# A change to a kernel

A Trainium2 kernel in raw Bass. Each change is traced through the code before it is run; then its result is given, and at the end why.

## The inputs

From the reference program:

~~~python
kernel_name = 'mk_flamingo_gated_d1_seqx_r8_0d9f3b'
~~~

The reference program's inputs, by name, type and shape:

~~~text
x: float32 [16, 64, 256]
ctx_2048: float32 [16, 64, 256]
g_xattn: float32 [1]
g_ffn: float32 [1]
L0_xattn_wq: float32 [256, 2048]
L0_xattn_wk: float32 [256, 512]
L0_xattn_wv: float32 [256, 512]
L0_xattn_wo: float32 [2048, 256]
L0_xattn_wk_ctx: float32 [256, 512]
L0_xattn_wv_ctx: float32 [256, 512]
L0_xattn_q_norm_w: float32 [128]
L0_xattn_k_norm_w: float32 [128]
L0_ffn_gate_w: float32 [256, 768]
L0_ffn_up_w: float32 [256, 768]
L0_ffn_down_w: float32 [768, 256]
L0_ffn_gate_scale: float32 [768]
L0_ffn_up_scale: float32 [768]
L0_ffn_down_scale: float32 [256]
~~~

## The kernel

This version passes the check below. Parts that the changes do not touch are left out, as marked.

~~~python
import math
from contextlib import ExitStack
import numpy as np
import concourse.bass as bass
from concourse import mybir
BATCHES, LEN, HID = 16, 64, 256
HEADS, GROUPS, DIM = 16, 4, 128
FF = 768
P = 128
TILES = BATCHES // 2
STEPS = TILES * GROUPS
HPG = HEADS // GROUPS
GW = HPG * DIM
KC = HID // P
FC = FF // P
HALF = DIM // 2
LN_EPS = 1e-5
RMS_EPS = 1e-6
MASKED = -1e30
FF_IN_SCALE = 64.0
E4M3_MIN_NORMAL = 2.0 ** -6
E4M3_ROUNDER = 1.5 * 2.0 ** 20
E4M3_OVERFLOW = 2.0 ** 120 / 460.0 * 256.0
EXPONENT_BITS = 0x7F800000
C_COS, C_SIN, C_MASK, C_ID, C_ALL = 0, DIM, 2 * DIM, 2 * DIM + LEN, 2 * DIM + LEN + P
KV_KINDS = ("k_ctx", "k_self", "v_ctx", "v_self")
CHUNKS = [("kv", 0), ("kv", 1), ("kv", 2), ("q", 0), ("kv", 3), ("q", 1), ("q", 2), ("gate", 0), ("o", 0),
          ("q", 3), ("gate", 1), ("o", 1), ("o", 2), ("up", 0), ("o", 3), ("up", 1), ("down", 0), ("down", 1)]
FF_CHUNKS = [c for c in CHUNKS if c[0] in ("gate", "up", "down")]
SPLIT_AT = {-5: [("kv", 0)], -4: [("kv", 1), ("kv", 2)], -3: [("q", 0)], -2: [("kv", 3)], -1: [("q", 1)],
            0: [("q", 2), ("o", 0)], 1: [("q", 3), ("o", 1)], 2: [("o", 2)], 3: [("o", 3)]}
SPLIT_ORDER = [c for at in sorted(SPLIT_AT) for c in SPLIT_AT[at] if c[0] != "o"]
ROUND_AT = {0: 0, 1: 1, 3: 2, 5: 3, 6: 4, 7: 5}
RING = 4
CHUNK_COLS = 1024
FIRST_STEP, LAST_STEP = -6, STEPS + 7
def build(nc, x, ctx_in, g_xattn, g_ffn, wq, wk, wv, wo, wk_ctx, wv_ctx, q_norm_w, k_norm_w,
# ... lines 38 to 40 left out
    ALU, ACT, AX = mybir.AluOpType, mybir.ActivationFunctionType, mybir.AxisListType
    with ExitStack() as stack:
        def sb(name, shape, dt=f32):
            return stack.enter_context(nc.sbuf_tensor(name, shape, dt))
        def bank(name):
            return stack.enter_context(nc.psum_tensor(name, [P, 512], f32))
        def sem(name):
            return stack.enter_context(nc.semaphore(name))
# ... lines 49 to 53 left out
        rope = sb("rope", [P, 4, DIM])
# ... lines 55 to 59 left out
        tanh_scale = sb("tanh_scale", [P, FC])
# ... lines 61 to 74 left out
        v_hi = sb("v_hi", [P, 2, 2, GW], f32r)
        v_lo = sb("v_lo", [P, 2, 2, GW], f32r)
        q_rot = sb("q_rot", [P, HPG, DIM])
        q_sin = sb("q_sin", [P, HPG, DIM])
        qt = sb("qt", [P, 2, HPG, LEN])
# ... lines 80 to 85 left out
        ot_hi = sb("ot_hi", [P, HPG, P], f32r)
# ... lines 87 to 93 left out
        row_sum = sb("row_sum", [P, 4])
        row_inv = sb("row_inv", [P, 4])
        k_ssq = sb("k_ssq", [P, HPG])
# ... lines 97 to 114 left out
        ps_t, ps_q, ps_s, ps_o, ps_f, ps_k, ps_y, ps_p = (
            bank(n) for n in ("ps_transposed", "ps_q", "ps_scores", "ps_attn", "ps_ff", "ps_kv", "ps_y", "ps_probs"))
# ... lines 117 to 122 left out
        tables_ready = sem("tables_ready")
        gates_ready = sem("gates_ready")
        scales_turned, scales_copied, scales_ready = sem("scales_turned"), sem("scales_copied"), sem("scales_ready")
# ... lines 126 to 132 left out
        kv_made = {kind: sem(f"{kind}_made") for kind in KV_KINDS}
        kc_squared, kc_var_ready, kc_inv_ready, kc_ready, kc_turned, kc_stored = (
            sem(n) for n in ("kc_squared", "kc_var_ready", "kc_inv_ready", "kc_ready", "kc_turned", "kc_stored"))
        ks_squared, ks_var_ready, ks_inv_ready, ks_roped, ks_added, ks_ready, ks_turned, ks_stored = (
            sem(n) for n in ("ks_squared", "ks_var_ready", "ks_inv_ready", "ks_roped", "ks_added", "ks_ready",
                             "ks_turned", "ks_stored"))
        vc_hi_ready, vc_lo_ready, vs_hi_ready, vs_lo_ready = (
            sem(n) for n in ("vc_hi_ready", "vc_lo_ready", "vs_hi_ready", "vs_lo_ready"))
# ... lines 141 to 143 left out
        ff_made, tanh_ready, gated_ready, fuse_ready, fuse_hi_ready, fuse_lo_ready = (
            sem(n) for n in ("ff_made", "tanh_ready", "gated_ready", "fuse_ready", "fuse_hi_ready", "fuse_lo_ready"))
        down_made, down_scaled, result_ready = sem("down_made"), sem("down_scaled"), sem("result_ready")
        q_made, q_squared, q_cos_ready, q_sin_ready, q_rot_ready, ssq_moved, q_scale_ready, q_turned, qt_ready = (
            sem(n) for n in ("q_made", "q_squared", "q_cos_ready", "q_sin_ready", "q_rot_ready", "ssq_moved",
                             "q_scale_ready", "q_turned", "qt_ready"))
        scores_made, max_ready, bias_ready, exp_ready, inv_ready, probs_ready, probs_turned, pt_hi_ready, pt_lo_ready = (
            sem(n) for n in ("scores_made", "max_ready", "bias_ready", "exp_ready", "inv_ready", "probs_ready",
                             "probs_turned", "pt_hi_ready", "pt_lo_ready"))
        attn_made, ot_hi_ready, ot_lo_ready, y_made = (
            sem(n) for n in ("attn_made", "ot_hi_ready", "ot_lo_ready", "y_made"))
        def step(u, k):
            return u * (2 * GROUPS) + k
        def tile(u, m):
            return u * 2 + m
        def is_step(u, k):
            return not isinstance(u, int) or 0 <= step(u, k) < STEPS
        def is_tile(u, m):
            return not isinstance(u, int) or 0 <= tile(u, m) < TILES
        def run_steps(eng, one_step):
            for k in range(FIRST_STEP, 2 * GROUPS):
                one_step(0, k)
            with eng.Fori(1, TILES // 2 - 1) as u:
                for k in range(2 * GROUPS):
                    one_step(u, k)
            last = TILES // 2 - 1
            for k in range(LAST_STEP - step(last, 0)):
                one_step(last, k)
        def at_step(u, k):
            return step(u, k) if isinstance(u, int) else None
        def kv_bank(u, m, j):
            return (ps_k, ps_f, ps_o, ps_p)[j] if first_tile(u, m) else ps_k
        def ff_bank(u, m, piece):
            return {0: ps_f, 1: ps_k, 2: ps_s, None: ps_q}[piece] if last_tile(u, m) else ps_f
        def piece_at(m, j):
            return {2: (0, m - 1), 3: (1, m - 1), 0: (2, m - 2), 1: (None, m - 2)}[j]
        def piece_before(m, j):
            return piece_at(m, j - 1) if j else piece_at(m - 1, GROUPS - 1)
        def tanh_part(u, m, piece):
            if last_tile(u, m) and piece:
                return probs[:, 2 * piece - 2:2 * piece, :]
            return tanh_g[:, :, :]
        def fuse_part(u, m, piece):
            if last_tile(u, m) and piece:
                return k_cos[:, 2 * piece - 2:2 * piece, :]
            return fuse[:, :, :]
        def first_tile(u, m):
            return isinstance(u, int) and tile(u, m) == 0
        def last_tile(u, m):
            return isinstance(u, int) and tile(u, m) == TILES - 1
        def four(ap):
            return ap[:, :].rearrange("p (h d) -> p h d", h=4)
        def rotated(ap):
            return ap.rearrange("p h (f j) -> p h f j", f=2)[:, :, ::-1, :]
        def halves(ap):
            return ap.rearrange("p h (f j) -> p h f j", f=2)
        def over_heads(row):
            return row.unsqueeze(1).broadcast_to([P, HPG, DIM])
        def staged(n, cols):
            return stage[:, n % RING, 0:cols]
# ... lines 204 to 264 left out
            def load_context(u, m):
                sp.wait_ge(xc_turned, tile(u, m) + 1)
                sp.dma_start(ctx_sb[:, m, :].unsqueeze(1), ctx_rows[:, bass.ds(tile(u, m + 2), 1), :])\
                  .then_inc(ctx_in_sem[m], 16)
            def store_tile(u, m):
                sp.wait_ge(result_ready, tile(u, m) + 1)
                for r in range(2):
                    sp.dma_start(out_by_half[1 - r][:, bass.ds(tile(u, m), 1), :],
                                 x1[r * LEN:(r + 1) * LEN, m % 2, :].unsqueeze(1)).then_inc(x1_free[m % 2], 16)
# ... lines 274 to 292 left out
            def three_passes(dst, lhs, rhs, terms):
                n, passes = 0, [(0, 0), (0, 1), (1, 0)]
                for i in range(terms):
                    for a, b in passes:
                        last = nc.tensor.matmul(dst, lhs(a, i), rhs(b, i), start=(n == 0),
                                                stop=(n == 3 * terms - 1))
                        n += 1
                return last
            def turn(dst, srcs):
                for i, src in enumerate(srcs):
                    last = nc.tensor.matmul(dst[:, i * P:(i + 1) * P], src, ident, start=True, stop=True,
                                            is_transpose=True)
                return last
# ... lines 306 to 324 left out
            def turn_context_keys(u, k):
                m, j = divmod(k, GROUPS)
                if j == 1 and is_tile(u, m + 1):
                    pe.wait_ge(kc_ready, tile(u, m + 1) + 1)
                    turn(ps_t, [kn[:, h, :] for h in range(GROUPS)]).then_inc(kc_turned, 1)
# ... lines 330 to 474 left out
        def _(act):
            def weight_hi(kind, i):
                n = CHUNKS.index((kind, i))
                act.wait_ge(chunk_in[n], 16)
                dst = {"kv": w_kv, "q": w_q, "o": w_o}[kind][0]
                nc.scalar.activation(dst[:, i].rearrange("p c n -> p (c n)"), staged(n, CHUNK_COLS), ACT.Copy)\
                    .then_inc(wo_hi_ready if kind == "o" else w_hi_ready, 1)
            def split_weights(u, k):
                for kind, i in SPLIT_AT.get(at_step(u, k), ()):
                    weight_hi(kind, i)
            def square_heads(src, dst):
                for h in range(HPG):
                    last = nc.scalar.activation(squares[:, h, :], src[:, h * DIM:(h + 1) * DIM], ACT.Square,
                                                accum_out=dst[:, h:h + 1])
                return last
            def fuse_high(u, k):
                m, j = divmod(k, GROUPS)
                piece, ff_m = piece_before(m, j)
                if is_tile(u, ff_m) and piece is not None:
                    act.wait_ge(fuse_ready, tile(u, ff_m) * 3 + piece + 1)
                    nc.scalar.activation(fuse_hi[:, 2 * piece:2 * piece + 2, :], fuse_part(u, ff_m, piece), ACT.Copy)\
                        .then_inc(fuse_hi_ready, 1)
            def one_step(u, k):
                m, j = divmod(k, GROUPS)
                par, nxt = m % 2, (m + 1) % 2
                if is_step(u, k - 2):
                    act.wait_ge(attn_made, step(u, k - 2) + 1)
                    nc.scalar.activation(ot_hi[:, :, :].rearrange("p h (r l) -> p r h l", r=2),
                                         ps_o[:, :].rearrange("p (r h l) -> p r h l", r=2, h=HPG), ACT.Copy)\
                        .then_inc(ot_hi_ready, 1)
                if is_step(u, k):
                    act.wait_ge(q_turned, step(u, k) + 1)
                    nc.scalar.activation(qt[:, :, :, :], ps_t[:, :].rearrange("p (h r l) -> p r h l", h=HPG, r=2),
                                         ACT.Copy).then_inc(qt_ready, 1)
                if at_step(u, k) == -1:
                    split_weights(u, k)
                if j == 1 and is_tile(u, m + 1):
                    t1 = tile(u, m + 1)
                    act.wait_ge(kv_made["k_ctx"], t1 + 1)
                    if is_step(u, k):
                        act.wait_ge(q_squared, step(u, k) + 1)
                    if isinstance(u, int) and t1 == 0:
                        act.wait_ge(tables_ready, 6)
                    if is_tile(u, m):
                        act.wait_ge(ks_var_ready, t1)
                    square_heads(kv_bank(u, m + 1, 0), k_ssq).then_inc(kc_squared, 1)
                piece, ff_m = piece_before(m, j)
                if is_tile(u, ff_m) and piece is not None:
                    act.wait_ge(ff_made, tile(u, ff_m) * 3 + piece + 1)
                    if isinstance(u, int) and tile(u, ff_m) == 0 and piece == 0:
                        act.wait_ge(scales_ready, 2)
                    for i in range(2):
                        c = 2 * piece + i
                        last = nc.scalar.activation(tanh_part(u, ff_m, piece)[:, i, :], ff_bank(u, ff_m, piece)[:, i * P:(i + 1) * P], ACT.Tanh,
                                                    scale=tanh_scale[:, c:c + 1])
                    last.then_inc(tanh_ready, 1)
                if j == 3 and is_tile(u, m + 1):
                    act.wait_ge(kv_made["v_ctx"], tile(u, m + 1) + 1)
                    for c in range(2):
                        last = nc.scalar.activation(v_hi[c * LEN:(c + 1) * LEN, nxt, 1 - c, :],
                                                    kv_bank(u, m + 1, 2)[c * LEN:(c + 1) * LEN, :], ACT.Copy)
                    last.then_inc(vc_hi_ready, 1)
                if j == 0 and is_tile(u, m):
                    act.wait_ge(kv_made["v_self"], tile(u, m) + 1)
                    for r in range(2):
                        last = nc.scalar.activation(v_hi[r * LEN:(r + 1) * LEN, par, r, :],
                                                    kv_bank(u, m, 3)[r * LEN:(r + 1) * LEN, :], ACT.Copy)
                    last.then_inc(vs_hi_ready, 1)
                if is_step(u, k + 1):
                    act.wait_ge(q_made, step(u, k + 1) + 1)
                    if is_step(u, k):
                        act.wait_ge(ssq_moved, step(u, k) + 1)
                    if j == 1 and is_tile(u, m + 1):
                        act.wait_ge(kc_squared, tile(u, m + 1) + 1)
                    if j == 3 and is_tile(u, m + 1):
                        act.wait_ge(ks_squared, tile(u, m + 1) + 1)
                    square_heads(ps_q, ssq).then_inc(q_squared, 1)
                after_last = isinstance(u, int) and step(u, k) >= STEPS
                if not after_last:
                    fuse_high(u, k)
                if j == 0 and is_tile(u, m + 1):
                    act.wait_ge(xc_turned, tile(u, m + 1) + 1)
                    nc.scalar.activation(xt[0][:, nxt, :, :], four(ps_t), ACT.Copy).then_inc(xt_hi_ready, 1)
                if j == 2 and is_tile(u, m - 1):
                    act.wait_ge(x2_turned, tile(u, m - 1) + 1)
                    nc.scalar.activation(x2t[0][:, :, :].rearrange("p c n -> p (c n)"), ps_t[:, 0:HID], ACT.Copy)\
                        .then_inc(x2_hi_ready, 1)
                if j == 3 and is_tile(u, m + 1):
                    act.wait_ge(ks_turned, tile(u, m + 1) + 1)
                    nc.scalar.activation(kt[:, nxt, :, 0:4:3, :],
                                         ps_t[:, :].rearrange("p (g c m) -> p g c m", g=GROUPS, c=2), ACT.Copy)\
# ... lines 566 to 568 left out
                if j == 2 and is_tile(u, m + 1):
                    t1 = tile(u, m + 1)
                    act.wait_ge(ks_roped, t1 + 1)
                    act.wait_ge(kc_var_ready, t1 + 1)
                    act.wait_ge(q_squared if is_step(u, k + 1) else kc_squared,
                                step(u, k + 1) + 1 if is_step(u, k + 1) else t1 + 1)
                    square_heads(kv_bank(u, m + 1, 1), k_ssq).then_inc(ks_squared, 1)
                if is_step(u, k - 1):
                    act.wait_ge(probs_turned, step(u, k - 1) + 1)
                    nc.scalar.activation(pt_hi[:, :], ps_p[:, :], ACT.Copy).then_inc(pt_hi_ready, 1)
                if after_last:
                    fuse_high(u, k)
                if j == 1 and is_tile(u, m + 1):
                    act.wait_ge(kc_turned, tile(u, m + 1) + 1)
                    nc.scalar.activation(kt[:, nxt, :, 2:0:-1, :],
                                         ps_t[:, :].rearrange("p (g c m) -> p g c m", g=GROUPS, c=2), ACT.Copy,
                                         scale=k_w_col[:, 0:1]).then_inc(kc_stored, 1)
                if is_step(u, k):
                    act.wait_ge(bias_ready, step(u, k) + 1)
                    for i in range(4):
                        last = nc.scalar.activation(probs[:, i, :], ps_s[:, i * P:(i + 1) * P], ACT.Exp,
                                                    bias=exp_bias[:, i:i + 1], scale=q_scale[:, k % 2, i:i + 1],
                                                    accum_out=row_sum[:, i:i + 1])
                    last.then_inc(exp_ready, 1)
                if isinstance(u, int) and step(u, k) >= 0:
                    split_weights(u, k)
                if at_step(u, k) == -1:
                    act.wait_ge(late_in, 16 * 5)
                    nc.scalar.activation(tanh_gates[:, :], gates[:, :], ACT.Tanh).then_inc(gates_ready, 1)
            run_steps(act, one_step)
        @block.vector
        def _(dve):
            def as_f32(ap):
                return ap.bitcast(f32)
            def weight_lo(kind, i):
                n = CHUNKS.index((kind, i))
                dve.wait_ge(w_hi_ready, SPLIT_ORDER.index((kind, i)) + 1)
                hi, lo = {"kv": w_kv, "q": w_q}[kind]
                nc.vector.tensor_tensor(lo[:, i].rearrange("p c n -> p (c n)"), staged(n, CHUNK_COLS),
                                        as_f32(hi[:, i].rearrange("p c n -> p (c n)")), ALU.subtract)\
                    .then_inc(w_lo_ready, 1)
            def rounding_constant(i):
                n = CHUNKS.index(FF_CHUNKS[i])
                dve.wait_ge(chunk_in[n], 16)
                if i:
                    dve.wait_ge(quant_done, i)
                nc.vector.tensor_scalar(quant_m[:, :].bitcast(u32), staged(n, FF).bitcast(u32), EXPONENT_BITS, None,
                                        ALU.bitwise_and).then_inc(quant_exp, 1)
                dve.wait_ge(quant_exp, i + 1)
                nc.vector.tensor_scalar(quant_m[:, :], quant_m[:, :], E4M3_MIN_NORMAL, E4M3_ROUNDER,
                                        ALU.max, ALU.mult).then_inc(quant_round, 1)
            def round_weights(i):
                n = CHUNKS.index(FF_CHUNKS[i])
                dve.wait_ge(quant_round, i + 1)
                nc.vector.tensor_tensor(staged(n, FF), staged(n, FF), quant_m[:, :], ALU.add).then_inc(quant_sum, 1)
                dve.wait_ge(quant_sum, i + 1)
                nc.vector.tensor_tensor(staged(n, FF), staged(n, FF), quant_m[:, :], ALU.subtract)\
                    .then_inc(quant_diff, 1)
            def out_of_range(i):
                n = CHUNKS.index(FF_CHUNKS[i])
                dve.wait_ge(quant_diff, i + 1)
                nc.vector.tensor_scalar(quant_m[:, :], staged(n, FF), E4M3_OVERFLOW, 0.0, ALU.mult, ALU.mult)\
                    .then_inc(quant_nan, 1)
            def tables():
                dve.wait_ge(const_in, 16)
                nc.vector.tensor_copy(mask[:, :], const[:, C_MASK:C_MASK + LEN]).then_inc(tables_ready, 1)
                nc.vector.tensor_copy(ident_bf[:, :], ident).then_inc(tables_ready, 1)
                dve.wait_ge(small_in, 16 * 7)
                for n in range(4):
                    col = C_COS if n % 2 == 0 else C_SIN
                    nc.vector.tensor_tensor(rope[:, n, :], const[:, col:col + DIM], rope[:, n, :], ALU.mult)\
                        .then_inc(tables_ready, 1)
            def scales():
                dve.wait_ge(scales_turned, 1)
                nc.vector.tensor_copy(ff_scales[:, :, :].rearrange("p a c -> p (a c)"), ps_y[:, 0:2 * FC])\
                    .then_inc(scales_copied, 1)
                dve.wait_ge(scales_copied, 1)
                nc.vector.tensor_scalar(tanh_scale[:, :], ff_scales[:, 0, :], 0.5 / FF_IN_SCALE, None, ALU.mult)\
                    .then_inc(scales_ready, 1)
                nc.vector.scalar_tensor_tensor(fuse_scale[:, :], ff_scales[:, 0, :], 0.5 / FF_IN_SCALE ** 2,
                                               ff_scales[:, 1, :], ALU.mult, ALU.mult).then_inc(scales_ready, 1)
            def down_row_scale():
                dve.wait_ge(gates_ready, 1)
                nc.vector.tensor_scalar(down_rows[:, :], down_rows[:, :], tanh_gates[:, 1:2], None, ALU.mult)\
                    .then_inc(scales_ready, 1)
            def x_tile(u, m):
                if isinstance(u, int):
                    return x_sb[:, tile(u, m), :]
                return x_sb[:, bass.ds(tile(u, m), 1), :].rearrange("p a n -> p (a n)")
            def one_step(u, k):
                m, j = divmod(k, GROUPS)
                par, nxt = m % 2, (m + 1) % 2
                if is_step(u, k - 2):
                    dve.wait_ge(ot_hi_ready, step(u, k - 2) + 1)
                    nc.vector.tensor_tensor(ot_lo[:, :, :].rearrange("p h (r l) -> p r h l", r=2),
                                            ps_o[:, :].rearrange("p (r h l) -> p r h l", r=2, h=HPG),
                                            as_f32(ot_hi[:, :, :]).rearrange("p h (r l) -> p r h l", r=2), ALU.subtract)\
                        .then_inc(ot_lo_ready, 1)
                if j == 2 and is_tile(u, m - 1):
                    dve.wait_ge(x2_inv_ready, tile(u, m - 1) + 1)
                    if is_tile(u, m + 1):
                        dve.wait_ge(xc_turned, tile(u, m + 1) + 1)
                    nc.vector.tensor_scalar(x2n[:, :], x1[:, nxt, :], x2_mean[:, 0:1], x2_inv[:, 0:1],
                                            ALU.subtract, ALU.mult).then_inc(x2_ready, 1)
                if j == 3 and is_tile(u, m + 2):
                    dve.wait_ge(ln_inv_ready, tile(u, m + 2) + 1)
# ... lines 675 to 678 left out
                    nc.vector.tensor_scalar(xn[:, :], x_tile(u, m + 2), ln_mean[:, 0:1], ln_inv[:, 0:1],
                                            ALU.subtract, ALU.mult).then_inc(xn_ready, 1)
                if j == 1 and is_tile(u, m + 1):
                    t1 = tile(u, m + 1)
# ... lines 683 to 710 left out
                if j == 2 and is_tile(u, m + 1):
                    t1 = tile(u, m + 1)
                    dve.wait_ge(kv_made["k_self"], t1 + 1)
                    dve.wait_ge(kc_turned, t1 + 1)
                    nc.vector.tensor_tensor(k_cos[:, :, :], four(kv_bank(u, m + 1, 1)), over_heads(rope[:, 2, :]), ALU.mult)
                    nc.vector.tensor_tensor(halves(k_sin[:, :, :]), rotated(four(kv_bank(u, m + 1, 1))),
                                            halves(over_heads(rope[:, 3, :])), ALU.mult).then_inc(ks_roped, 1)
                if j == 3 and is_tile(u, m + 1):
                    dve.wait_ge(vc_hi_ready, tile(u, m + 1) + 1)
                    for c in range(2):
                        rows = slice(c * LEN, (c + 1) * LEN)
                        last = nc.vector.tensor_tensor(v_lo[rows, nxt, 1 - c, :], kv_bank(u, m + 1, 2)[rows, :],
                                                       as_f32(v_hi[rows, nxt, 1 - c, :]), ALU.subtract)
                    last.then_inc(vc_lo_ready, 1)
                if j == 0 and is_tile(u, m):
                    dve.wait_ge(vs_hi_ready, tile(u, m) + 1)
                    for r in range(2):
                        rows = slice(r * LEN, (r + 1) * LEN)
                        last = nc.vector.tensor_tensor(v_lo[rows, par, r, :], kv_bank(u, m, 3)[rows, :],
                                                       as_f32(v_hi[rows, par, r, :]), ALU.subtract)
                    last.then_inc(vs_lo_ready, 1)
                if j == 1 and is_tile(u, m + 1):
                    dve.wait_ge(kc_inv_ready, tile(u, m + 1) + 1)
                    if is_tile(u, m):
                        dve.wait_ge(ks_turned, tile(u, m) + 1)
                    nc.vector.tensor_tensor(kn[:, :, :], four(kv_bank(u, m + 1, 0)), k_inv[:, :].unsqueeze(2).broadcast_to([P, HPG, DIM]),
                                            ALU.mult).then_inc(kc_ready, 1)
                if is_step(u, k + 1):
                    dve.wait_ge(q_squared, step(u, k + 1) + 1)
                    if is_step(u, k):
                        dve.wait_ge(q_turned, step(u, k) + 1)
                    nc.vector.tensor_tensor(q_rot[:, :, :], four(ps_q), over_heads(rope[:, 0, :]), ALU.mult)\
                        .then_inc(q_cos_ready, 1)
                    if is_step(u, k):
                        dve.wait_ge(q_rot_ready, step(u, k) + 1)
                    nc.vector.tensor_tensor(halves(q_sin[:, :, :]), rotated(four(ps_q)), halves(over_heads(rope[:, 1, :])),
                                            ALU.mult).then_inc(q_sin_ready, 1)
                if j == 2 and is_tile(u, m - 1):
                    dve.wait_ge(x2_hi_ready, tile(u, m - 1) + 1)
                    nc.vector.tensor_tensor(x2t[1][:, :, :].rearrange("p c n -> p (c n)"), ps_t[:, 0:HID],
# ... lines 751 to 756 left out
                if j == 2 and is_tile(u, m + 1):
                    dve.wait_ge(ks_squared, tile(u, m + 1) + 1)
                    dve.wait_ge(kc_inv_ready, tile(u, m + 1) + 1)
                    nc.vector.tensor_scalar(k_var[:, :], k_ssq[:, :], 1.0 / DIM, RMS_EPS, ALU.mult, ALU.add)\
# ... lines 761 to 789 left out
                if is_step(u, k + 1):
                    if is_step(u, k):
                        dve.wait_ge(q_scale_ready, step(u, k) + 1)
                    for r in range(2):
                        for hh in range(2):
                            last = nc.vector.tensor_scalar(ssq_rows[hh * LEN:(hh + 1) * LEN, 2 * r:2 * r + 2],
                                                           ssq[r * LEN:(r + 1) * LEN, hh::2], DIM * RMS_EPS, None,
                                                           ALU.add)
                    last.then_inc(ssq_moved, 1)
                if j == 2 and is_tile(u, m + 2):
                    nc.vector.bn_aggr(ln_mean[:, :], ln_stats[:, :]).then_inc(ln_averaged, 1)
                    dve.wait_ge(ln_averaged, ln_count)
                    if is_tile(u, m + 1):
                        dve.wait_ge(ln_inv_ready, ln_count - 1)
                    nc.vector.tensor_scalar(ln_var[:, :], ln_mean[:, 1:2], LN_EPS, None, ALU.add).then_inc(ln_var_ready, 1)
                if j == 1 and is_tile(u, m - 1):
                    nc.vector.bn_aggr(x2_mean[:, :], x2_stats[:, :]).then_inc(x2_averaged, 1)
                    dve.wait_ge(x2_averaged, count)
                    if is_tile(u, m - 2):
                        dve.wait_ge(x2_inv_ready, count - 1)
                    nc.vector.tensor_scalar(x2_var[:, :], x2_mean[:, 1:2], LN_EPS, FF_IN_SCALE ** -2, ALU.add, ALU.mult)\
                        .then_inc(x2_var_ready, 1)
                if at_step(u, k) in ROUND_AT:
                    rounding_constant(ROUND_AT[step(u, k)])
                if at_step(u, k) == -GROUPS:
                    tables()
                if at_step(u, k) == -1:
                    scales()
                for kind, i in SPLIT_AT.get(at_step(u, k), ()):
                    if kind != "o":
                        weight_lo(kind, i)
                if isinstance(u, int) and step(u, k) == 0:
                    down_row_scale()
                if at_step(u, k) in ROUND_AT:
                    round_weights(ROUND_AT[step(u, k)])
                if is_step(u, k):
                    dve.wait_ge(exp_ready, step(u, k) + 1)
                    nc.vector.reciprocal(row_inv[:, :], row_sum[:, :]).then_inc(inv_ready, 1)
                if at_step(u, k) in ROUND_AT:
                    out_of_range(ROUND_AT[step(u, k)])
            run_steps(dve, one_step)
        @block.gpsimd
        def _(pool):
            def inverse_root(dst, src):
                return nc.gpsimd.tensor_tensor(dst, src, minus_half[:, 0:src.shape[1]], ALU.pow)
            def wo_lo(g):
                n = CHUNKS.index(("o", g))
                pool.wait_ge(wo_hi_ready, g + 1)
                nc.gpsimd.tensor_tensor(w_o[1][:, g].rearrange("p h n -> p (h n)"), staged(n, CHUNK_COLS),
                                        w_o[0][:, g].rearrange("p h n -> p (h n)").bitcast(f32), ALU.subtract)\
                    .then_inc(wo_lo_ready, 1)
            def quantize_store(i):
                kind, c = FF_CHUNKS[i]
                pool.wait_ge(quant_nan, i + 1)
                if kind == "down":
                    dst = w_down[:, c * (FC // 2):(c + 1) * (FC // 2), :].rearrange("p c n -> p (c n)")
                else:
                    dst = w_ff[:, ("gate", "up").index(kind), c, :]
                nc.gpsimd.tensor_tensor(dst, staged(CHUNKS.index(FF_CHUNKS[i]), FF), quant_m[:, :], ALU.add)\
                    .then_inc(quant_done, 1)
            def one_step(u, k):
# ... lines 851 to 863 left out
                if is_tile(u, ff_m) and piece is not None:
# ... lines 865 to 867 left out
                    nc.gpsimd.tensor_tensor(fuse_lo[:, 2 * piece:2 * piece + 2, :], fuse_part(u, ff_m, piece), hi.bitcast(f32),
                                            ALU.subtract).then_inc(fuse_lo_ready, 1)
                if is_tile(u, ff_m) and piece is None:
                    pool.wait_ge(down_scaled, tile(u, ff_m) + 1)
# ... lines 872 to 878 left out
                if is_step(u, k + 1):
                    pool.wait_ge(q_sin_ready, step(u, k + 1) + 1)
                    nc.gpsimd.tensor_tensor(q_rot[:, :, :], q_rot[:, :, :], q_sin[:, :, :], ALU.add)\
                        .then_inc(q_rot_ready, 1)
                if j == 2 and is_tile(u, m + 1):
                    t1 = tile(u, m + 1)
                    pool.wait_ge(ks_var_ready, t1 + 1)
                    pool.wait_ge(kc_ready, t1 + 1)
# ... lines 887 to 892 left out
                if is_step(u, k + 1):
                    pool.wait_ge(ssq_moved, step(u, k + 1) + 1)
                    if is_step(u, k - 1):
                        pool.wait_ge(exp_ready, step(u, k - 1) + 1)
                    inverse_root(q_scale[:, (k + 1) % 2, :], ssq_rows[:, :]).then_inc(q_scale_ready, 1)
                if j == 2 and is_tile(u, m + 2):
# ... lines 899 to 905 left out
                if is_step(u, k):
                    pool.wait_ge(inv_ready, step(u, k) + 1)
                    nc.gpsimd.tensor_tensor(probs[:, :, :], probs[:, :, :], row_inv[:, :].unsqueeze(2).broadcast_to([P, 4, P]),
                                            ALU.mult).then_inc(probs_ready, 1)
                if at_step(u, k) in ROUND_AT:
                    quantize_store(ROUND_AT[step(u, k)])
            nc.gpsimd.memset(minus_half[:, :], -0.5).then_inc(half_set, 1)
            for i in range(2):
# ... lines 914 to 916 left out
_INS = ["x", "ctx_2048", "g_xattn", "g_ffn", "L0_xattn_wq", "L0_xattn_wk", "L0_xattn_wv", "L0_xattn_wo",
        "L0_xattn_wk_ctx", "L0_xattn_wv_ctx", "L0_xattn_q_norm_w", "L0_xattn_k_norm_w", "L0_ffn_gate_w",
        "L0_ffn_up_w", "L0_ffn_down_w", "L0_ffn_gate_scale", "L0_ffn_up_scale", "L0_ffn_down_scale"]
def shape_constants():
    inv_freq = (1.0 / 10000.0 ** (np.arange(0, DIM, 2, dtype=np.float32) / DIM)).astype(np.float32)
    angles = np.outer(np.arange(LEN, dtype=np.float32), inv_freq)
    angles = np.concatenate([angles, angles], -1)
    sign = np.where(np.arange(DIM) < HALF, -1.0, 1.0).astype(np.float32)
    table = np.zeros((P, C_ALL), np.float32)
    table[:, C_COS:C_COS + DIM] = np.tile(np.cos(angles), (2, 1))
    table[:, C_SIN:C_SIN + DIM] = np.tile(np.sin(angles) * sign, (2, 1))
    late = np.arange(LEN)[None, :] > np.arange(LEN)[:, None]
    table[:, C_MASK:C_MASK + LEN] = np.tile(np.where(late, MASKED, 0.0), (2, 1))
    table[:, C_ID:C_ID + P] = np.eye(P)
    return table
def kernel(**inputs):
# ... lines 933 to 937 left out
    for name, a in given:
        arrays[f"in_{name}_dram"] = a
        args.append(nc.dram_tensor(f"in_{name}_dram", a.shape, mybir.dt.from_np(a.dtype), kind="ExternalInput").ap())
    args.append(nc.dram_tensor("out_0_dram", (BATCHES, LEN, HID), mybir.dt.float32, kind="ExternalOutput").ap())
# ... lines 942 to 945 left out
~~~

## The check

Each version is built for the chip and then run in the instruction-level simulator with its race detector on. The run must end, and the outputs must be finite and agree with the reference within bounds. A version can fail by a data race, a semaphore race, a deadlock, NaN or inf, wrong values, a read of memory that it has not written, or a refusal by the build. The simulator fills memory that was never written with NaN and refuses most reads of bytes that still belong to an earlier tile.

## Change 1, to the kernel above

~~~diff
--- before.py
+++ after.py
@@ -30,7 +30,7 @@
 SPLIT_AT = {-5: [("kv", 0)], -4: [("kv", 1), ("kv", 2)], -3: [("q", 0)], -2: [("kv", 3)], -1: [("q", 1)],
             0: [("q", 2), ("o", 0)], 1: [("q", 3), ("o", 1)], 2: [("o", 2)], 3: [("o", 3)]}
 SPLIT_ORDER = [c for at in sorted(SPLIT_AT) for c in SPLIT_AT[at] if c[0] != "o"]
-ROUND_AT = {0: 0, 1: 1, 3: 2, 5: 3, 6: 4, 7: 5}
+ROUND_AT = {0: 0, 2: 1, 3: 2, 5: 3, 6: 4, 7: 5}
 RING = 4
 CHUNK_COLS = 1024
 FIRST_STEP, LAST_STEP = -6, STEPS + 7
@@ -494,40 +494,9 @@
                     act.wait_ge(fuse_ready, tile(u, ff_m) * 3 + piece + 1)
                     nc.scalar.activation(fuse_hi[:, 2 * piece:2 * piece + 2, :], fuse_part(u, ff_m, piece), ACT.Copy)\
                         .then_inc(fuse_hi_ready, 1)
-            def one_step(u, k):
+            def values_high(u, k):
                 m, j = divmod(k, GROUPS)
                 par, nxt = m % 2, (m + 1) % 2
-                if is_step(u, k - 2):
-                    act.wait_ge(attn_made, step(u, k - 2) + 1)
-                    nc.scalar.activation(ot_hi[:, :, :].rearrange("p h (r l) -> p r h l", r=2),
-                                         ps_o[:, :].rearrange("p (r h l) -> p r h l", r=2, h=HPG), ACT.Copy)\
-                        .then_inc(ot_hi_ready, 1)
-                if is_step(u, k):
-                    act.wait_ge(q_turned, step(u, k) + 1)
-                    nc.scalar.activation(qt[:, :, :, :], ps_t[:, :].rearrange("p (h r l) -> p r h l", h=HPG, r=2),
-                                         ACT.Copy).then_inc(qt_ready, 1)
-                if at_step(u, k) == -1:
-                    split_weights(u, k)
-                if j == 1 and is_tile(u, m + 1):
-                    t1 = tile(u, m + 1)
-                    act.wait_ge(kv_made["k_ctx"], t1 + 1)
-                    if is_step(u, k):
-                        act.wait_ge(q_squared, step(u, k) + 1)
-                    if isinstance(u, int) and t1 == 0:
-                        act.wait_ge(tables_ready, 6)
-                    if is_tile(u, m):
-                        act.wait_ge(ks_var_ready, t1)
-                    square_heads(kv_bank(u, m + 1, 0), k_ssq).then_inc(kc_squared, 1)
-                piece, ff_m = piece_before(m, j)
-                if is_tile(u, ff_m) and piece is not None:
-                    act.wait_ge(ff_made, tile(u, ff_m) * 3 + piece + 1)
-                    if isinstance(u, int) and tile(u, ff_m) == 0 and piece == 0:
-                        act.wait_ge(scales_ready, 2)
-                    for i in range(2):
-                        c = 2 * piece + i
-                        last = nc.scalar.activation(tanh_part(u, ff_m, piece)[:, i, :], ff_bank(u, ff_m, piece)[:, i * P:(i + 1) * P], ACT.Tanh,
-                                                    scale=tanh_scale[:, c:c + 1])
-                    last.then_inc(tanh_ready, 1)
                 if j == 3 and is_tile(u, m + 1):
                     act.wait_ge(kv_made["v_ctx"], tile(u, m + 1) + 1)
                     for c in range(2):
@@ -540,6 +509,9 @@
                         last = nc.scalar.activation(v_hi[r * LEN:(r + 1) * LEN, par, r, :],
                                                     kv_bank(u, m, 3)[r * LEN:(r + 1) * LEN, :], ACT.Copy)
                     last.then_inc(vs_hi_ready, 1)
+            def square_queries(u, k):
+                m, j = divmod(k, GROUPS)
+                par, nxt = m % 2, (m + 1) % 2
                 if is_step(u, k + 1):
                     act.wait_ge(q_made, step(u, k + 1) + 1)
                     if is_step(u, k):
@@ -549,6 +521,48 @@
                     if j == 3 and is_tile(u, m + 1):
                         act.wait_ge(ks_squared, tile(u, m + 1) + 1)
                     square_heads(ps_q, ssq).then_inc(q_squared, 1)
+            def tanh_gate(u, piece, ff_m):
+                if is_tile(u, ff_m) and piece is not None:
+                    act.wait_ge(ff_made, tile(u, ff_m) * 3 + piece + 1)
+                    if isinstance(u, int) and tile(u, ff_m) == 0 and piece == 0:
+                        act.wait_ge(scales_ready, 2)
+                    for i in range(2):
+                        c = 2 * piece + i
+                        last = nc.scalar.activation(tanh_part(u, ff_m, piece)[:, i, :], ff_bank(u, ff_m, piece)[:, i * P:(i + 1) * P], ACT.Tanh,
+                                                    scale=tanh_scale[:, c:c + 1])
+                    last.then_inc(tanh_ready, 1)
+            def one_step(u, k):
+                m, j = divmod(k, GROUPS)
+                par, nxt = m % 2, (m + 1) % 2
+                if is_step(u, k - 2):
+                    act.wait_ge(attn_made, step(u, k - 2) + 1)
+                    nc.scalar.activation(ot_hi[:, :, :].rearrange("p h (r l) -> p r h l", r=2),
+                                         ps_o[:, :].rearrange("p (r h l) -> p r h l", r=2, h=HPG), ACT.Copy)\
+                        .then_inc(ot_hi_ready, 1)
+                if is_step(u, k):
+                    act.wait_ge(q_turned, step(u, k) + 1)
+                    nc.scalar.activation(qt[:, :, :, :], ps_t[:, :].rearrange("p (h r l) -> p r h l", h=HPG, r=2),
+                                         ACT.Copy).then_inc(qt_ready, 1)
+                if j == 1 and is_tile(u, m + 1):
+                    t1 = tile(u, m + 1)
+                    act.wait_ge(kv_made["k_ctx"], t1 + 1)
+                    if is_step(u, k):
+                        act.wait_ge(q_squared, step(u, k) + 1)
+                    if isinstance(u, int) and t1 == 0:
+                        act.wait_ge(tables_ready, 6)
+                    if is_tile(u, m):
+                        act.wait_ge(ks_var_ready, t1)
+                    square_heads(kv_bank(u, m + 1, 0), k_ssq).then_inc(kc_squared, 1)
+                for (piece, ff_m), last in ((piece_before(m, j), False), (piece_at(m, j), True)):
+                    if last_tile(u, ff_m) == last:
+                        tanh_gate(u, piece, ff_m)
+                if at_step(u, k) == -1:
+                    square_queries(u, k)
+                    split_weights(u, k)
+                    values_high(u, k)
+                else:
+                    values_high(u, k)
+                    square_queries(u, k)
                 after_last = isinstance(u, int) and step(u, k) >= STEPS
                 if not after_last:
                     fuse_high(u, k)
@@ -578,6 +592,8 @@
                     nc.scalar.activation(pt_hi[:, :], ps_p[:, :], ACT.Copy).then_inc(pt_hi_ready, 1)
                 if after_last:
                     fuse_high(u, k)
+                if isinstance(u, int) and step(u, k) >= 0:
+                    split_weights(u, k)
                 if j == 1 and is_tile(u, m + 1):
                     act.wait_ge(kc_turned, tile(u, m + 1) + 1)
                     nc.scalar.activation(kt[:, nxt, :, 2:0:-1, :],
@@ -590,8 +606,6 @@
                                                     bias=exp_bias[:, i:i + 1], scale=q_scale[:, k % 2, i:i + 1],
                                                     accum_out=row_sum[:, i:i + 1])
                     last.then_inc(exp_ready, 1)
-                if isinstance(u, int) and step(u, k) >= 0:
-                    split_weights(u, k)
                 if at_step(u, k) == -1:
                     act.wait_ge(late_in, 16 * 5)
                     nc.scalar.activation(tanh_gates[:, :], gates[:, :], ACT.Tanh).then_inc(gates_ready, 1)
@@ -607,6 +621,10 @@
                 nc.vector.tensor_tensor(lo[:, i].rearrange("p c n -> p (c n)"), staged(n, CHUNK_COLS),
                                         as_f32(hi[:, i].rearrange("p c n -> p (c n)")), ALU.subtract)\
                     .then_inc(w_lo_ready, 1)
+            def split_weights(u, k):
+                for kind, i in SPLIT_AT.get(at_step(u, k), ()):
+                    if kind != "o":
+                        weight_lo(kind, i)
             def rounding_constant(i):
                 n = CHUNKS.index(FF_CHUNKS[i])
                 dve.wait_ge(chunk_in[n], 16)
@@ -655,6 +673,36 @@
                 if isinstance(u, int):
                     return x_sb[:, tile(u, m), :]
                 return x_sb[:, bass.ds(tile(u, m), 1), :].rearrange("p a n -> p (a n)")
+            def values_low(u, k):
+                m, j = divmod(k, GROUPS)
+                par, nxt = m % 2, (m + 1) % 2
+                if j == 3 and is_tile(u, m + 1):
+                    dve.wait_ge(vc_hi_ready, tile(u, m + 1) + 1)
+                    for c in range(2):
+                        rows = slice(c * LEN, (c + 1) * LEN)
+                        last = nc.vector.tensor_tensor(v_lo[rows, nxt, 1 - c, :], kv_bank(u, m + 1, 2)[rows, :],
+                                                       as_f32(v_hi[rows, nxt, 1 - c, :]), ALU.subtract)
+                    last.then_inc(vc_lo_ready, 1)
+                if j == 0 and is_tile(u, m):
+                    dve.wait_ge(vs_hi_ready, tile(u, m) + 1)
+                    for r in range(2):
+                        rows = slice(r * LEN, (r + 1) * LEN)
+                        last = nc.vector.tensor_tensor(v_lo[rows, par, r, :], kv_bank(u, m, 3)[rows, :],
+                                                       as_f32(v_hi[rows, par, r, :]), ALU.subtract)
+                    last.then_inc(vs_lo_ready, 1)
+            def rotate_queries(u, k):
+                m, j = divmod(k, GROUPS)
+                par, nxt = m % 2, (m + 1) % 2
+                if is_step(u, k + 1):
+                    dve.wait_ge(q_squared, step(u, k + 1) + 1)
+                    if is_step(u, k):
+                        dve.wait_ge(q_turned, step(u, k) + 1)
+                    nc.vector.tensor_tensor(q_rot[:, :, :], four(ps_q), over_heads(rope[:, 0, :]), ALU.mult)\
+                        .then_inc(q_cos_ready, 1)
+                    if is_step(u, k):
+                        dve.wait_ge(q_rot_ready, step(u, k) + 1)
+                    nc.vector.tensor_tensor(halves(q_sin[:, :, :]), rotated(four(ps_q)), halves(over_heads(rope[:, 1, :])),
+                                            ALU.mult).then_inc(q_sin_ready, 1)
             def one_step(u, k):
                 m, j = divmod(k, GROUPS)
                 par, nxt = m % 2, (m + 1) % 2
@@ -664,6 +712,8 @@
                                             ps_o[:, :].rearrange("p (r h l) -> p r h l", r=2, h=HPG),
                                             as_f32(ot_hi[:, :, :]).rearrange("p h (r l) -> p r h l", r=2), ALU.subtract)\
                         .then_inc(ot_lo_ready, 1)
+                if at_step(u, k) == -1:
+                    rotate_queries(u, k)
                 if j == 2 and is_tile(u, m - 1):
                     dve.wait_ge(x2_inv_ready, tile(u, m - 1) + 1)
                     if is_tile(u, m + 1):
@@ -715,36 +765,17 @@
                     nc.vector.tensor_tensor(k_cos[:, :, :], four(kv_bank(u, m + 1, 1)), over_heads(rope[:, 2, :]), ALU.mult)
                     nc.vector.tensor_tensor(halves(k_sin[:, :, :]), rotated(four(kv_bank(u, m + 1, 1))),
                                             halves(over_heads(rope[:, 3, :])), ALU.mult).then_inc(ks_roped, 1)
-                if j == 3 and is_tile(u, m + 1):
-                    dve.wait_ge(vc_hi_ready, tile(u, m + 1) + 1)
-                    for c in range(2):
-                        rows = slice(c * LEN, (c + 1) * LEN)
-                        last = nc.vector.tensor_tensor(v_lo[rows, nxt, 1 - c, :], kv_bank(u, m + 1, 2)[rows, :],
-                                                       as_f32(v_hi[rows, nxt, 1 - c, :]), ALU.subtract)
-                    last.then_inc(vc_lo_ready, 1)
-                if j == 0 and is_tile(u, m):
-                    dve.wait_ge(vs_hi_ready, tile(u, m) + 1)
-                    for r in range(2):
-                        rows = slice(r * LEN, (r + 1) * LEN)
-                        last = nc.vector.tensor_tensor(v_lo[rows, par, r, :], kv_bank(u, m, 3)[rows, :],
-                                                       as_f32(v_hi[rows, par, r, :]), ALU.subtract)
-                    last.then_inc(vs_lo_ready, 1)
                 if j == 1 and is_tile(u, m + 1):
                     dve.wait_ge(kc_inv_ready, tile(u, m + 1) + 1)
                     if is_tile(u, m):
                         dve.wait_ge(ks_turned, tile(u, m) + 1)
                     nc.vector.tensor_tensor(kn[:, :, :], four(kv_bank(u, m + 1, 0)), k_inv[:, :].unsqueeze(2).broadcast_to([P, HPG, DIM]),
                                             ALU.mult).then_inc(kc_ready, 1)
-                if is_step(u, k + 1):
-                    dve.wait_ge(q_squared, step(u, k + 1) + 1)
-                    if is_step(u, k):
-                        dve.wait_ge(q_turned, step(u, k) + 1)
-                    nc.vector.tensor_tensor(q_rot[:, :, :], four(ps_q), over_heads(rope[:, 0, :]), ALU.mult)\
-                        .then_inc(q_cos_ready, 1)
-                    if is_step(u, k):
-                        dve.wait_ge(q_rot_ready, step(u, k) + 1)
-                    nc.vector.tensor_tensor(halves(q_sin[:, :, :]), rotated(four(ps_q)), halves(over_heads(rope[:, 1, :])),
-                                            ALU.mult).then_inc(q_sin_ready, 1)
+                if at_step(u, k) != -1:
+                    values_low(u, k)
+                    rotate_queries(u, k)
+                else:
+                    values_low(u, k)
                 if j == 2 and is_tile(u, m - 1):
                     dve.wait_ge(x2_hi_ready, tile(u, m - 1) + 1)
                     nc.vector.tensor_tensor(x2t[1][:, :, :].rearrange("p c n -> p (c n)"), ps_t[:, 0:HID],
@@ -809,22 +840,23 @@
                         dve.wait_ge(x2_inv_ready, count - 1)
                     nc.vector.tensor_scalar(x2_var[:, :], x2_mean[:, 1:2], LN_EPS, FF_IN_SCALE ** -2, ALU.add, ALU.mult)\
                         .then_inc(x2_var_ready, 1)
+                if isinstance(u, int) and step(u, k) >= 0:
+                    split_weights(u, k)
                 if at_step(u, k) in ROUND_AT:
                     rounding_constant(ROUND_AT[step(u, k)])
                 if at_step(u, k) == -GROUPS:
                     tables()
                 if at_step(u, k) == -1:
                     scales()
-                for kind, i in SPLIT_AT.get(at_step(u, k), ()):
-                    if kind != "o":
-                        weight_lo(kind, i)
+                if isinstance(u, int) and step(u, k) < 0:
+                    split_weights(u, k)
+                if is_step(u, k):
+                    dve.wait_ge(exp_ready, step(u, k) + 1)
+                    nc.vector.reciprocal(row_inv[:, :], row_sum[:, :]).then_inc(inv_ready, 1)
                 if isinstance(u, int) and step(u, k) == 0:
                     down_row_scale()
                 if at_step(u, k) in ROUND_AT:
                     round_weights(ROUND_AT[step(u, k)])
-                if is_step(u, k):
-                    dve.wait_ge(exp_ready, step(u, k) + 1)
-                    nc.vector.reciprocal(row_inv[:, :], row_sum[:, :]).then_inc(inv_ready, 1)
                 if at_step(u, k) in ROUND_AT:
                     out_of_range(ROUND_AT[step(u, k)])
             run_steps(dve, one_step)
@@ -880,6 +912,8 @@
                     pool.wait_ge(q_sin_ready, step(u, k + 1) + 1)
                     nc.gpsimd.tensor_tensor(q_rot[:, :, :], q_rot[:, :, :], q_sin[:, :, :], ALU.add)\
                         .then_inc(q_rot_ready, 1)
+                if isinstance(u, int) and step(u, k) < 2 * GROUPS and step(u, k - 1) in ROUND_AT:
+                    quantize_store(ROUND_AT[step(u, k - 1)])
                 if j == 2 and is_tile(u, m + 1):
                     t1 = tile(u, m + 1)
                     pool.wait_ge(ks_var_ready, t1 + 1)
@@ -907,7 +941,7 @@
                     pool.wait_ge(inv_ready, step(u, k) + 1)
                     nc.gpsimd.tensor_tensor(probs[:, :, :], probs[:, :, :], row_inv[:, :].unsqueeze(2).broadcast_to([P, 4, P]),
                                             ALU.mult).then_inc(probs_ready, 1)
-                if at_step(u, k) in ROUND_AT:
+                if at_step(u, k) == 2 * GROUPS - 1:
                     quantize_store(ROUND_AT[step(u, k)])
             nc.gpsimd.memset(minus_half[:, :], -0.5).then_inc(half_set, 1)
             for i in range(2):
~~~

### Trace

1. Hunks in order.
- `ROUND_AT`: gate chunk 1 is rounded at step 2, not step 1.
- ACT: `values_high`, `square_queries` and `tanh_gate` become helpers (`v_hi`, `ssq`, `tanh_g`/`probs`).
- ACT `one_step`: at step -1 the query squares come before the weight split and the values. A loop calls `tanh_gate` with `piece_before` for ordinary tiles and with `piece_at` for the last tile.
- ACT: for steps >= 0, `split_weights` moves ahead of the context-key store and the Exp.
- DVE: `split_weights`, `values_low` and `rotate_queries` become helpers. At step -1 the rotation runs near the top. The split comes before `rounding_constant` for steps >= 0. The reciprocal comes before `down_row_scale` and `round_weights`.
- Pool: `quantize_store` for step s runs in step s+1 after the `q_rot` add, with step 7's own store kept in step 7.

2. Rounding schedule. The stores are 0→pool step 1, 1→3, 2→4, 3→6, 4→7, 5→end of 7. `isinstance(u, int)` excludes step 8, which runs in the `Fori`, so store 5 happens once. Does DVE wait on a store that waits on DVE? At step 3, `rounding_constant(2)` waits `quant_done` 2. Pool makes it after `q_sin_ready` 5, which DVE raises in `rotate_queries` earlier in step 3. At step 6 it waits for 4, and pool step 6 needs `q_sin_ready` 8, raised earlier in DVE step 6. At step 7, index 5 waits for 5 in the same way. Pool enters each step after `inv_ready`, which DVE raised one step earlier. The printed lines close no cycle here.

3. Ring slots, `n % RING`. ("o", 1) is n=11, slot 3, following n=7 (gate 0). Its load presumably needs store 0, in pool step 1. ACT now waits for chunk 11 before the Exp of step 1. Pool step 1 needs `q_sin_ready` 3, which comes from DVE step 1 after `q_squared` 3, and ACT raises that before its split. ("o", 3) is n=14, slot 2, after n=10: store 1 in pool step 3 needs `q_sin_ready` 5 and so `q_squared` 5, again ahead of ACT's split. `load_chunk` is left out, but the printed order has no cycle through the Exp.

4. Step -1 on ACT: k=-1, m=-1, j=3. `square_queries` waits `q_made` 1 and `ks_squared` 1; the latter was raised in ACT step -2. The query weights of group 0 are split at step -3. DVE's early `rotate_queries` waits `q_squared` 1, which ACT raises before waiting for anything of DVE step -1 among the printed lines. `rope` was written in DVE step -4, and ACT's first key squares wait `tables_ready` 6. DVE's later `q_squared` wait comes through that same ACT chain, so the table reads are ordered. `values_low` still waits `vc_hi_ready`. This part closes.

5. The reciprocal earlier in DVE still waits `exp_ready`. `quant_m` is untouched by it, and `round_weights` keeps `quant_round`. `down_row_scale` still waits `gates_ready`, raised at the end of ACT step -1. Nothing is lost.

6. Tanh timing, ordinary tile. In a middle trip with symbolic u, `last_tile` is False, so only the `piece_before` entry runs, as before. With u=0, tile 0 piece 0 is made at k=6 and its tanh is at k=7. This is unchanged.

7. Tanh timing, last tile. The final call set is u=3, k=0..14. Tile 7 is m=1. `piece_at(m, j)` gives (0, 1) at k=10 (m=2, j=2), (1, 1) at k=11 and (2, 1) at k=12. The old code reached piece 0 through `piece_before` at k=11, global step 35. The new loop reaches it at k=10, step 34. The `tanh_ready` count stays in sequence, because tile 6 piece 2 is at k=9.
For k=10 the call executes `act.wait_ge(ff_made, tile(u, ff_m) * 3 + piece + 1)` = 7*3+0+1 = 22.

8. What must happen before `ff_made` 22? Piece 0 of tile 7 is a feed-forward product of tile 7's normalized x2. That operand is `x2t`. Its high half is written by ACT itself, under `if j == 2 and is_tile(u, m - 1):`. For k=10, m-1=1, which is tile 7, so the write is in this same step 34. It waits `x2_turned` 8 and raises `x2_hi_ready` to 8.

9. Where does that stand in ACT's order? In `one_step` the sequence is ot_hi, qt, k_ctx squares, the tanh loop, values/squares, `fuse_high`, xt, then x2t. The tanh call is ahead of the x2t copy. Could another earlier trip supply tile 7's x2t? The condition gives m-1=1 with j=2 only at k=10; k=2 gives tile 6-1=5 (m-1=-1), and k=6 gives tile 6. So only the blocked instruction sequence can supply it. The Trainium skill's PSUM page calls the ScalarE queue strict FIFO, so the later copy cannot pass the waiting one.

10. Could `ff_made` already be 22 from something else? Waits of `tile*3+piece+1` in the passing code fix three increments per tile, so tiles 0 to 6 give 21. The 22nd is tile 7's piece 0. `feed_forward` is left out, but its matmul on tile 7 cannot precede the data of tile 7: the low half on DVE also waits `dve.wait_ge(x2_hi_ready, tile(u, m - 1) + 1)` = 8. Hence the cycle: ACT waits `ff_made` 22; PE needs x2t of tile 7; ACT produces its high half only after the wait.

11. Pieces 1 and 2, if reached, write `probs`, whose last transpose of step 31 is awaited by ACT at step 32 through `probs_turned`. The buffer use itself would be ordered. `tanh_g` for piece 0 follows `ff_made` of the same bank `ps_f` as tile 6; the gating reader's release lies in unprinted PE lines.

12. Forecast. The re-timed rounding, the step -1 reordering and the early splits close on the printed lines. The last tile's tanh, moved to the step that makes its input, stands ahead of the x2t copy on one in-order engine. That stall is met on every schedule at step 34, so a hang is expected before any output comparison.

Verdict before the run: it deadlocks (chance of passing: 4 in 100).

### Result

The version deadlocked.

~~~text
DeadlockException: Deadlock detected!
simulate(): machine quiescent with 21 timeline(s) still parked — deadlock:
  core 0 I-170: parked on SemWait { wait: SyncWait { sync_type: semaphore, id: 190, ant_name: Some("result_ready"), wait_mode: sem_ge_imm, wait_value: Some(8), wait_reg: None }, receive_overhead_ns: 0 }
  core 0 I-2026: parked on SemWait { wait: SyncWait { sync_type: semaphore, id: 181, ant_name: Some("x2_lo_ready"), wait_mode: sem_ge_imm, wait_value: Some(8), wait_reg: None }, receive_overhead_ns: 12 }
  core 0 I-2842: parked on SemWait { wait: SyncWait { sync_type: semaphore, id: 182, ant_name: Some("ff_made"), wait_mode: sem_ge_imm, wait_value: Some(22), wait_reg: None }, receive_overhead_ns: 8 }
  core 0 I-3921: parked on SemWait { wait: SyncWait { sync_type: semaphore, id: 180, ant_name: Some("x2_hi_ready"), wait_mode: sem_ge_imm, wait_value: Some(8), wait_reg: None }, receive_overhead_ns: 7 }
[cut]
~~~

## Trying a fix

Steps 9 and 10 of the trace found this: ACT is parked on `ff_made` 22, and the waits for `x2_hi_ready` 8 and `x2_lo_ready` 8 hang on its later `x2t` copy. The last tile's `tanh_gate` must follow that copy; after `fuse_high` keeps that wait's order too.

~~~diff
--- before.py
+++ after.py
@@ -554,7 +554,7 @@
                         act.wait_ge(ks_var_ready, t1)
                     square_heads(kv_bank(u, m + 1, 0), k_ssq).then_inc(kc_squared, 1)
-                for (piece, ff_m), last in ((piece_before(m, j), False), (piece_at(m, j), True)):
-                    if last_tile(u, ff_m) == last:
-                        tanh_gate(u, piece, ff_m)
+                piece, ff_m = piece_before(m, j)
+                if not last_tile(u, ff_m):
+                    tanh_gate(u, piece, ff_m)
                 if at_step(u, k) == -1:
                     square_queries(u, k)
@@ -593,4 +593,7 @@
                 if after_last:
                     fuse_high(u, k)
+                    piece, ff_m = piece_at(m, j)
+                    if last_tile(u, ff_m):
+                        tanh_gate(u, piece, ff_m)
                 if isinstance(u, int) and step(u, k) >= 0:
                     split_weights(u, k)
~~~

At step 34 ACT now raises `x2_hi_ready` 8 before it waits `ff_made` 22. Pieces 0, 1 and 2 of tile 7 still run once each, at steps 34, 35 and 36, all inside `after_last`, so `tanh_ready` keeps its count. Steps 35 and 36 run for the first time with this timing, and the gating lines on DVE are left out; `probs` was released at step 32. A hidden fault there is unlikely. Chance of passing: 91 in 100.

The patched version passed the check.

The run confirms that the cycle at step 34 is gone and that steps 35 and 36 finish with the new timing; the patched version was not run on a chip. The patch cures the fault with more order than it needs: at steps 35 and 36 `tanh_gate` now also stands behind `fuse_high` and its `fuse_ready` wait. Right after the `x2t[0]` copy is another place.

## Why change 1 failed

The rule is that a wait must not precede, on an in-order engine, the instruction that its producer needs. The order comes from the code, and strict FIFO for ScalarE from the Trainium skill's PSUM page. The passing kernel called `piece_before` only, which put this tanh at step 35, after the copy. A chip would hang too (not run), because the wait can never be met.

The trace in hindsight. The forecast was right, by the right cause; steps 7 to 10 decided it and hold. Step 8 inferred PE's need of `x2t` with `feed_forward` left out; the parked wait on `x2_lo_ready` 8 supports it. Step 3 rested on "presumably needs store 0", with `load_chunk` left out; the patched version keeps those hunks and passes, so together the re-timed rounding, ring order and step -1 reordering pass the simulator, though no run tested each alone. Step 11 left the release of `ps_f` to unprinted PE lines; the patched version still issues that tanh in step 34 and passes.

To carry over. When a wait is moved to an earlier place, list what its producer still needs and check that none of it is issued later on the waiting in-order engine, also in a special case such as the last tile.
